# A change to a kernel

A Trainium2 kernel in raw Bass. Each change is traced through the code before it is run; then its result is given, and at the end why.

## The inputs

The reference program's inputs, by name, type and shape:

~~~text
x: float32 [100000, 128]
src: int32 [25000]
dst: int32 [25000]
edge_attr_16: float32 [25000, 16]
edge_attr_64: float32 [25000, 64]
L0_gnn_W: float32 [128, 256]
L0_gnn_b: float32 [128]
L1_gnn_Wl: float32 [128, 128]
L1_gnn_bl: float32 [128]
L1_gnn_Wr: float32 [128, 128]
L1_gnn_br: float32 [128]
L1_gnn_att: float32 [128]
L1_gnn_bias: float32 [128]
L2_gnn_W_sim: float32 [128, 64]
L2_gnn_b_sim: float32 [64]
L2_gnn_w_vec: float32 [64, 1]
L2_gnn_b_vec: float32 [1]
L2_gnn_W1: float32 [128, 64]
L2_gnn_b1: float32 [64]
L2_gnn_W2: float32 [64, 128]
L2_gnn_b2: float32 [128]
L3_gnn_global_state: float32 [64]
L3_gnn_msg_w1: float32 [256, 128]
L3_gnn_msg_b1: float32 [128]
L3_gnn_msg_w2: float32 [128, 128]
L3_gnn_msg_b2: float32 [128]
L3_gnn_upd_w1: float32 [320, 128]
L3_gnn_upd_b1: float32 [128]
L3_gnn_upd_w2: float32 [128, 128]
L3_gnn_upd_b2: float32 [128]
L3_gnn_ln_gamma: float32 [128]
L3_gnn_ln_beta: float32 [128]
~~~

## The kernel

This version passes the check below. Parts that the changes do not touch are left out, as marked.

~~~python
import concourse.bass as bass
from concourse import mybir
from contextlib import ExitStack
F32 = mybir.dt.float32
I32 = mybir.dt.int32
BF16 = mybir.dt.bfloat16
ALU = mybir.AluOpType
ACT = mybir.ActivationFunctionType
AX = mybir.AxisListType
P = 128
D = 128
K = 4
# ... lines 13 to 15 left out
ALL = 5
# ... lines 17 to 68 left out
def await_step(eng, due, u, step_done):
    eng.wait_ge(step_done[(u - 1) % 2], due + (2 - u % 2) * ALL)
def await_step_but_one(eng, due, u, step_done):
    if not (isinstance(due, int) and due == 0):
        eng.wait_ge(step_done[u % 2], due + u % 2 * ALL)
def tiles(buf):
    return [buf[:, k * P:(k + 1) * P] for k in range(K)]
def build(nc, v, out):
# ... lines 77 to 81 left out
    with ctx:
        def sb(name, shape, dt=F32):
            return ctx.enter_context(nc.sbuf_tensor(name, shape, dt))
# ... lines 85 to 88 left out
        sp_waited, pool_checked, act_waited, pe_entered = (
            sem(n) for n in ("sp_waited", "pool_checked", "act_waited", "pe_entered"))
        table_loaded = sem("table_loaded")
        table_loads = [0]
        def load_root_table(act):
            table_loads[0] += 1
            act.activation(inverse_root[:], var[1][:], ACT.Sqrt).then_inc(table_loaded, 1)
# ... lines 96 to 98 left out
        tables = [dram(f"state_{n}", (N, D)) for n in (1, 2, 3)]
# ... lines 100 to 104 left out
        dst2 = dram("dst_state_2", (GROUPS * G, D))
        dst_readout = dram("dst_readout", (GROUPS * G, D))
        edge_x = [dram(f"x_at_{n}", (GROUPS * 2 * P, G // 2)) for n in ("src", "dst")]
        readout = dram("readout", (N + 2 * G, D))
        MASKS = ("goes_on", "restart", "is_first", "restart_back", "holds")
        mask_rows = {m: dram(m, (GROUPS, G)) for m in (*MASKS, "source")}
        RING = 79
        arena = sb("arena", [P, RING * G])
        bank = [ctx.enter_context(nc.psum_tensor(f"bank{i}", [P, G], F32)) for i in range(8)]
        class Rings:
# ... lines 115 to 121 left out
            def wide(self, n):
# ... lines 123 to 141 left out
        for name in ("L0_b", "bl", "br", "bias", "b_vec", "msg_b1", "msg_b2", "upd_b1", "bl_br", "bl_bias",
# ... lines 143 to 152 left out
        wide = {}
        for name in ("gamma", "beta"):
            wide[name] = sb("n_" + name, [P, G])
# ... lines 156 to 169 left out
        gap, spread, gap2, shift = (sb(n, [P, 3 * K]) for n in ("gap", "spread", "gap2", "shift"))
        root, inverse_root, square, product, factor = (
            sb(n, [P, 3 * K]) for n in ("root", "inverse_root", "square", "product", "factor"))
        mean2, var, rstd = ([sb(f"{n}{i}", [P, 3 * K]) for i in range(2)] for n in ("mean2", "var", "rstd"))
        def prepare():
# ... lines 175 to 189 left out
            neighbour = [sb(f"dst_{n}", [P, GROUPS * K], I32) for n in ("before", "next")]
            differs = [scratch(P, GROUPS * K) for i in range(2)]
            mask = {m: arena[0:GROUPS, (i + 1) * G:(i + 2) * G] for i, m in enumerate((*MASKS, "source"))}
            r = {n: scratch(96, P) for n in ("bl", "bias", "upd_b2")}
# ... lines 194 to 203 left out
            pieces = [
# ... lines 205 to 207 left out
                (w["msg1x"][:], v["L3_gnn_msg_w1"][0:D, :]), (w["msg1e"][:], v["L3_gnn_msg_w1"][D:D + H, :]),
                (w["msg1g"][:], v["L3_gnn_msg_w1"][D + H:D + 2 * H, :]), (w["msg2"][:], v["L3_gnn_msg_w2"]),
                (w["upd1x"][:], v["L3_gnn_upd_w1"][0:D, :]), (w["upd1a"][:], v["L3_gnn_upd_w1"][D:2 * D, :]),
                (w["upd1g"][:], v["L3_gnn_upd_w1"][2 * D:2 * D + H, :]), (w["upd2"][:], v["L3_gnn_upd_w2"]),
                (col["L0_b"][:], as_col(v["L0_gnn_b"])), (col["bl"][:], as_col(v["L1_gnn_bl"])),
                (col["br"][:], as_col(v["L1_gnn_br"])), (col["bias"][:], as_col(v["L1_gnn_bias"])),
# ... lines 214 to 219 left out
                (r["bias"][:], as_row(v["L1_gnn_bias"]).to_broadcast([96, P])),
# ... lines 221 to 227 left out
            with nc.Block() as block:
# ... lines 229 to 251 left out
                def _(dve):
# ... lines 253 to 263 left out
                    for i in range(2):
                        dve.memset(mean2[i][:], 0.0)
                        dve.memset(var[i][:], 1.0)
# ... lines 267 to 277 left out
                    dve.tensor_tensor(col["bl_bias"][:], col["bl"][:], col["bias"][:], ALU.add)
                    for k in range(K):
                        at = slice(k * P, (k + 1) * P)
                        dve.tensor_copy(wide["gamma"][:, at], raw_gamma[:])
                        dve.tensor_copy(wide["beta"][:, at], raw_beta[:])
                    dve.tensor_tensor(bias_row["xl_bias"][:], r["bl"][:], r["bias"][:], ALU.add)
# ... lines 284 to 287 left out
                    dve.tensor_scalar(row_mean[:], row_mean[:], -1.0 / D, None, ALU.mult)
# ... lines 289 to 370 left out
        def ln_stats(dve, buf, at):
            for k, tile in enumerate(tiles(buf)):
                dve.bn_stats(stats[:, at * K + k, :], tile)
        def ln_means(dve, n, u):
            dve.tensor_tensor(gap[:, 0:n], stats[:, 0:n, 1], stats[:, 0:n, 4], ALU.subtract)
            dve.scalar_tensor_tensor(spread[:, 0:n], stats[:, 0:n, 2], D * EPS, stats[:, 0:n, 5], ALU.add, ALU.add)
# ... lines 377 to 379 left out
        def ln_sum(dve, n, u):
            return dve.scalar_tensor_tensor(var[u % 2][:, 0:n], spread[:, 0:n], 1.0 / D, gap2[:, 0:n], ALU.mult,
# ... lines 382 to 389 left out
        def ln_power(pool, n, u):
            return pool.tensor_tensor(rstd[u % 2][:, 0:n], var[(u - 1) % 2][:, 0:n], half_neg[:, 0:n], ALU.pow)
        def ln_root(act, n, u, root_ready):
            act.activation(root[:, 0:n], var[(u - 1) % 2][:, 0:n], ACT.Sqrt).then_inc(root_ready, ALL)
# ... lines 394 to 398 left out
        def ln_newton_3(dve, n, u):
            dve.tensor_tensor(product[:, 0:n], square[:, 0:n], var[(u - 1) % 2][:, 0:n], ALU.mult)
        def ln_newton_4(dve, n):
            dve.tensor_scalar(factor[:, 0:n], product[:, 0:n], -0.5, 1.5, ALU.mult, ALU.add)
        def ln_newton_5(dve, n, u):
            return dve.tensor_tensor(rstd[u % 2][:, 0:n], inverse_root[:, 0:n], factor[:, 0:n], ALU.mult)
        def ln_shift(dve, n, u, ago=2):
            made = dve.scalar_tensor_tensor(shift[:, 0:n], mean2[(u - ago) % 2][:, 0:n], -0.5,
# ... lines 407 to 409 left out
        def ln_apply(eng, to, of, at, u, ago=2):
            for k in range(K):
                c = at * K + k
                last = eng.tensor_scalar(tiles(to)[k], tiles(of)[k], rstd[(u - ago + 1) % 2][:, c:c + 1],
                                         shift[:, c:c + 1], ALU.mult, ALU.add)
            return last
        def ln_apply_act(act, to, of, at, u, ago=2):
            for k in range(K):
                c = at * K + k
                last = act.activation(tiles(to)[k], tiles(of)[k], ACT.Identity, bias=shift[:, c:c + 1],
                                      scale=rstd[(u - ago + 1) % 2][:, c:c + 1])
            return last
        def turn(pe, to, of, width=D):
# ... lines 423 to 434 left out
        def sp_program(sp, step_done, name, groups, loads, stores, steps, first_full, end_full, freed=(), stores_first=False):
# ... lines 436 to 447 left out
            def body(t, u):
                await_step(sp, t * ALL, u, step_done)
# ... lines 450 to 475 left out
        def pool_program(pool, step_done, name, groups, gathers, scatter, steps, first_full, end_full, norms=0,
# ... lines 477 to 500 left out
            def body(t, u):
                if ahead:
                    await_step_but_one(pool, t * ALL, u, step_done)
                else:
                    await_step(pool, t * ALL, u, step_done)
                pool.sem_inc(pool_checked, 1)
# ... lines 507 to 516 left out
                if scatter and (not isinstance(t, int) or 0 <= t - at_lag < groups):
# ... lines 518 to 524 left out
                    else:
                        scattered.wait(pool, (u - 1) % 2)
                        pool.sem_inc(pool_checked, 1)
# ... lines 528 to 537 left out
                pool.sem_inc(pool_checked, 1)
# ... lines 539 to 547 left out
            if first_copies[0]:
                pool.wait_ge(indexed, first_copies[0])
                pool.sem_inc(pool_checked, 1)
# ... lines 551 to 586 left out
        def load_edges(table, width=D):
# ... lines 588 to 596 left out
        def pass_nodes_a():
            assert WIDE_GROUPS == 2 * GROUPS
            W = 2 * K
            new = Rings()
            edge_rows_at = [(i % 2, buf) for i, buf in enumerate(new(4))]
            x, x1, x2, y1 = (new.wide(4) for _ in range(4))
            x1t, hr = (new.wide(2) for _ in range(2))
# ... lines 604 to 606 left out
            var_ready, root_ready = sem("na_var"), sem("na_root")
# ... lines 608 to 610 left out
            C = 2 * W
            n_stats = sb("na_stats", [P, C, 6])
            n_gap, n_spread, n_gap2, n_var, n_root, n_inverse, n_product, n_factor, early = (
                sb(f"na_{n}", [P, C]) for n in ("gap", "spread", "gap2", "var_sum", "root_of", "inverse", "product",
                                                "factor", "early_shift"))
            n_mean2, n_rstd, shifts = ([sb(f"na_{n}{i}", [P, C]) for i in range(2)]
# ... lines 617 to 631 left out
            with nc.Block() as block:
                @block.sync
                def _(sp):
# ... lines 635 to 637 left out
                    sp_program(sp, step_done, "na", WIDE_GROUPS, [(0, x, load_wide(v["x"]))],
                               [(3, x1, load_wide(tables[0])), (8, x2, load_wide(tables[1])),
# ... lines 640 to 643 left out
                def _(pool):
                    pool.sem_inc(step_done[1], 2)
                    copies = [0, 0]
                    def body(t, u):
                        await_step(pool, t * ALL, u, step_done)
                        if not isinstance(t, int) or t < WIDE_GROUPS:
# ... lines 650 to 653 left out
                            pool.sem_inc(pool_checked, 1)
# ... lines 655 to 675 left out
                def _(act):
                    act.sem_inc(step_done[1], 2)
                    def norm_tile(to, of, k, at, u):
                        c = at * W + k
                        return act.activation(tiles_of(to)[k], tiles_of(of)[k], ACT.Identity,
                                              bias=shifts[(u - 1) % 2][:, c:c + 1],
                                              scale=n_rstd[(u - 1) % 2][:, c:c + 1])
                    def body(t, u, on):
                        await_step(act, t, u, step_done)
# ... lines 685 to 690 left out
                        act.wait_ge(var_ready, t + ALL)
                        act.activation(n_root[:], n_var[:], ACT.Sqrt).then_inc(root_ready, ALL)
                        if on(7):
                            for k in range(W):
                                norm_tile(x2[(u - 7) % 4], y1[(u - 7) % 4], k, 1, u)
# ... lines 696 to 712 left out
                def _(dve):
# ... lines 714 to 716 left out
                    def body(t, u, on):
                        await_step(dve, t, u, step_done)
                        if on(2):
                            for k in range(ON_ACT, W):
                                last = dve.tensor_scalar(tiles_of(x1[(u - 2) % 4])[k], tiles_of(x[(u - 2) % 4])[k],
                                                         n_rstd[(u - 1) % 2][:, k:k + 1],
                                                         shifts[(u - 1) % 2][:, k:k + 1], ALU.mult, ALU.add)
                            last.then_inc(x_read_dve, ALL)
                        else:
                            dve.sem_inc(x_read_dve, ALL)
                        dve.scalar_tensor_tensor(n_gap2[:], n_gap[:], 0.25, n_gap[:], ALU.mult, ALU.mult)
                        dve.drain()
                        dve.scalar_tensor_tensor(n_var[:], n_spread[:], 1.0 / D, n_gap2[:], ALU.mult,
                                                 ALU.add).then_inc(var_ready, ALL)
                        if on(5):
                            for i in range(2):
                                dve.tensor_tensor(half(y1[(u - 5) % 4], i), half(hr[(u - 1) % 2], i),
                                                  b_lin[(u - 1) % 2][i][:], ALU.add)
                        if on(0):
                            stat(x[u % 4], 0)
                        dve.wait_ge(root_ready, t + ALL)
                        dve.reciprocal(n_inverse[:], n_root[:])
                        dve.drain()
                        dve.tensor_tensor(n_product[:], n_var[:], n_inverse[:], ALU.mult)
                        dve.scalar_tensor_tensor(early[:], n_mean2[(u - 1) % 2][:], -0.5, n_inverse[:],
                                                 ALU.mult, ALU.mult)
                        if on(5):
                            stat(y1[(u - 5) % 4], 1)
                        dve.drain()
                        dve.scalar_tensor_tensor(n_factor[:], n_product[:], -0.5, n_inverse[:], ALU.mult, ALU.mult)
                        dve.tensor_tensor(n_gap[:], n_stats[:, :, 1], n_stats[:, :, 4], ALU.subtract)
                        dve.scalar_tensor_tensor(n_spread[:], n_stats[:, :, 2], D * EPS, n_stats[:, :, 5], ALU.add,
                                                 ALU.add)
                        dve.tensor_tensor(n_mean2[u % 2][:], n_stats[:, :, 1], n_stats[:, :, 4], ALU.add)
                        dve.drain()
                        dve.scalar_tensor_tensor(n_rstd[u % 2][:], n_factor[:], 1.5, n_inverse[:], ALU.add, ALU.mult)
                        dve.scalar_tensor_tensor(shifts[u % 2][:], n_factor[:], 1.5, early[:], ALU.add,
                                                 ALU.mult).then_inc(step_done[u % 2], 2)
                    for i in range(2):
                        dve.memset(shifts[i][:], 0.0)
                        dve.memset(n_mean2[i][:], 0.0)
                        dve.memset(n_rstd[i][:], 1.0)
                    dve.memset(n_gap[:], 0.0)
                    dve.memset(n_spread[:], float(D))
                    dve.memset(n_stats[:], 1.0)
                    dve.drain()
                    dve.sem_inc(step_done[1], 2)
                    ramped(dve, body, WIDE_GROUPS, STEPS, *RANGE)
                @block.tensor
                def _(pe):
                    pe.sem_inc(step_done[1], 2)
                    def body(t, u, on):
                        await_step(pe, t, u, step_done)
                        if on(3):
                            turn(pe, b_x1t[0], half(x1[(u - 3) % 4], 0)).then_inc(x1t_out, FIRST_HALF)
                            turn(pe, b_x1t[1], half(x1[(u - 3) % 4], 1)).then_inc(x1t_out, ALL - FIRST_HALF)
                        else:
                            pe.sem_inc(x1t_out, ALL)
                        if on(4):
                            natural_product(pe, b_h[0], half(x1t[(u - 1) % 2], 0), w["Wl"],
                                            row["xl_bias"]).then_inc(h_out, FIRST_HALF)
                            natural_product(pe, b_h[1], half(x1t[(u - 1) % 2], 1), w["Wl"],
                                            row["xl_bias"]).then_inc(h_out, ALL - FIRST_HALF)
                            for i in range(2):
                                last = natural_product(pe, b_lin[u % 2][i], half(x1t[(u - 1) % 2], i), w["Wlin"],
                                                       row["xl_bias_lin"])
                            last.then_inc(step_done[u % 2], 2)
                        else:
                            pe.sem_inc(h_out, ALL)
                            pe.drain()
                            pe.sem_inc(step_done[u % 2], 2)
                    ramped(pe, body, WIDE_GROUPS, STEPS, *RANGE)
        def pass_nodes_b():
# ... lines 790 to 796 stand in the diff
                bank[0], bank[1], bank[2], bank[3], bank[4], bank[5], bank[6:8])
            C = 3 * K
            used = [0]
            def small(n):
                used[0] += n
                return b_small[:, used[0] - n:used[0]]
            stats_p = small(C * 6).rearrange("p (c s) -> p c s", s=6)
            gap_p, gap2_p, inverse_p = (small(C) for _ in range(3))
            mean2_p = [small(K) for _ in range(2)]
            gamma_p = small(P)
            HALF = K // 2
            step_done = engines_done("nb")
            readt_out, act1_out, x3t_out, u_out = (
                sem(f"nb_{n}") for n in ("readout_turned", "prompt1_done", "x3_turned", "upd1_done"))
            shift_ready, normed, scaled, half_scaled, x3_read, prompt_read, var_ready, root_ready = (
                sem(f"nb_{n}") for n in ("shift", "normed", "scaled", "half_scaled", "x3_read", "prompt_read", "var",
                                         "root"))
            LAST = 15
            STEPS = NODE_GROUPS + LAST
            RANGE = full_range(NODE_GROUPS, LAST, 3)
            def place_dst_rows(buf, step):
                return buf, dst_readout[bass.ds(step * P, P), :]
            with nc.Block() as block:
                @block.sync
                def _(sp):
                    sp_program(sp, step_done, "nb", NODE_GROUPS,
                               [(0, read, load_rows(readout)), (3, x2, load_rows(tables[1]))],
                               [(6, x3, load_rows(tables[2])), (15, res, load_rows(out)),
                                (2, tiles(dst_rows), place_dst_rows)], STEPS, *RANGE)
                @block.gpsimd
                def _(pool):
                    pool.sem_inc(step_done[1], 2)
# ... lines 829 to 838 stand in the diff
                        if on(11):
                            for k in range(HALF, K):
                                last = pool.tensor_scalar(tiles(n4)[k], tiles(y4[(u - 11) % 4])[k],
                                                          rstd[(u - 1) % 2][:, K + k:K + k + 1], zero_col[:], ALU.mult,
                                                          ALU.add)
                            last.then_inc(normed, ALL)
                        else:
                            pool.sem_inc(normed, ALL)
                        if not isinstance(t, int) or t < NODE_GROUPS:
                            pool.wait_ge(indexed, copies[0] + copies[1])
                            pool.sem_inc(pool_checked, 1)
                            pool.indirect_dma_start(
                                out=tiles(dst_rows)[u], out_offset=None, in_=readout,
                                in_offset=bass.IndirectOffsetOnAxis(ap=index_now[0][:, u:u + 1],
# ... lines 853 to 859 stand in the diff
                        gathered.wait(pool, (u - 1) % 2)
                        pool.sem_inc(pool_checked, 1)
# ... lines 862 to 868 stand in the diff
                            pool.sem_inc(step_done[u % 2], 2)
                    first, last = RANGE
                    def within(t):
                        return lambda lag: 0 <= t - lag < NODE_GROUPS
                    for t in range(first):
                        body(t, t % UNROLL, within(t))
                    with pool.Fori(first, last - UNROLL + 1, UNROLL) as i:
                        gathered.enter(i, first)
                        copies[1] = i - first
                        for u in range(UNROLL):
                            body(i + u, u, lambda lag: True)
                    gathered.leave((last - first) // UNROLL)
                    copies[0] += last - first - UNROLL
                    copies[1] = 0
                    for t in range(last, STEPS):
                        body(t, t % UNROLL, within(t))
                @block.scalar
                def _(act):
                    act.sem_inc(step_done[1], 2)
                    def body(t, u, on):
                        await_step(act, t, u, step_done)
                        if on(0):
                            act.wait_ge(readt_out, t + ALL)
                            act.activation(readt[u % 2], b_readt[:], ACT.Copy)
                        if on(6):
                            act.wait_ge(x3t_out, t + ALL)
                            act.activation(x3t[u % 2], b_x3t[:], ACT.Copy)
                        act.wait_ge(var_ready, t + ALL)
                        act.activation(root[:], var[0][:], ACT.Sqrt).then_inc(root_ready, ALL)
                        if on(5):
                            act.wait_ge(x3_read, t + ALL)
                            for k in range(K):
                                act.activation(tiles(x3[(u - 5) % 4])[k], tiles(y2[(u - 5) % 4])[k], ACT.Copy,
                                               scale=rstd[(u - 1) % 2][:, k:k + 1])
                        if on(1):
                            act.wait_ge(act1_out, t + ALL)
                            act.activation(act1[u % 2][0:H, :], b_act1[0:H, :], ACT.Relu, bias=col["b1"][:])
                        if on(7):
                            act.wait_ge(u_out, t + ALL)
                            act.activation(h3[u % 2], b_u[:], ACT.Relu, bias=col["upd_c_node"][:])
                        act.wait_ge(shift_ready, t + ALL)
                        act.sem_inc(act_waited, 1)
                        if on(14):
# ... lines 912 to 918 stand in the diff
                            act.drain()
                            act.sem_inc(step_done[u % 2], 2)
                    load_root_table(act)
                    ramped(act, body, NODE_GROUPS, STEPS, *RANGE)
                @block.vector
                def _(dve):
                    dve.memset(b_small[:, 0:used[0] - P], 1.0)
                    dve.memset(gap[:], 0.0)
                    dve.memset(spread[:], 1.0)
                    dve.tensor_copy(gamma_p, wide["gamma"][:, 0:P])
                    for i in range(2):
                        dve.memset(act1[i][H:H + 1, :], 1.0)
                    dve.drain()
                    dve.sem_inc(step_done[1], 2)
                    def stat(buf, at):
# ... lines 934 to 973 stand in the diff
                        dve.scalar_tensor_tensor(factor[:], product[:], -0.5, inverse_p, ALU.mult, ALU.mult)
                        dve.tensor_copy(stats[:], stats_p)
                        dve.drain()
                        dve.tensor_tensor(gap_p, stats_p[:, :, 1], stats[:, :, 4], ALU.subtract)
                        dve.tensor_tensor(gap[:], stats_p[:, :, 1], stats[:, :, 4], ALU.subtract)
                        dve.scalar_tensor_tensor(spread[:], stats_p[:, :, 2], D * EPS, stats[:, :, 5], ALU.add, ALU.add)
                        dve.tensor_tensor(mean2_p[u % 2], stats_p[:, 2 * K:C, 1], stats[:, 2 * K:C, 4], ALU.add)
                        dve.scalar_tensor_tensor(rstd[u % 2][:, 0:C], factor[:], 1.5, inverse_p, ALU.add,
                                                 ALU.mult).then_inc(step_done[u % 2], 2)
                    ramped(dve, body, NODE_GROUPS, STEPS, *RANGE)
                @block.tensor
                def _(pe):
                    pe.sem_inc(step_done[1], 2)
                    def body(t, u, on):
                        await_step(pe, t, u, step_done)
                        if on(0):
                            turn(pe, b_readt, read[u % 4]).then_inc(readt_out, ALL)
                        else:
                            pe.sem_inc(readt_out, ALL)
                        if on(6):
                            turn(pe, b_x3t, x3[(u - 6) % 4]).then_inc(x3t_out, ALL)
                        else:
                            pe.sem_inc(x3t_out, ALL)
                        if on(1):
                            pe.matmul(b_act1[0:H, :], w["W1"][:], readt[(u - 1) % 2], start=True,
                                      stop=True).then_inc(act1_out, ALL)
                        else:
                            pe.sem_inc(act1_out, ALL)
                        if on(7):
                            pe.matmul(b_u[:], w["upd1x"][:], x3t[(u - 1) % 2], start=True,
                                      stop=True).then_inc(u_out, ALL)
                        else:
                            pe.sem_inc(u_out, ALL)
                        pe.wait_ge(prompt_read, t + ALL)
                        if on(2):
                            for k in range(K):
                                pe.matmul(b_prompt[:, k * P:(k + 1) * P],
                                          act1[(u - 1) % 2][0:H + 1, k * P:(k + 1) * P], w["W2"][:], start=True,
                                          stop=True)
                        if on(8):
                            natural_product(pe, b_delta[u % 2], h3[(u - 1) % 2], w["upd2"],
                                            row["upd_b2"]).then_inc(step_done[u % 2], 2)
                        else:
                            pe.drain()
                            pe.sem_inc(step_done[u % 2], 2)
                    ramped(pe, body, NODE_GROUPS, STEPS, *RANGE)
        def pass_l0():
            new = Rings()
            xs, xd, run, d1, d1t, yn, is_first = (new(4) for _ in range(7))
            xst, xdt, own, yt = (new(2) for _ in range(4))
            b_xs, b_xd, b_nbr, b_self, b_y, b_d1 = bank[0], bank[1], bank[2:4], bank[4], bank[5], bank[6]
            step_done = engines_done("l0")
            xs_out, xd_out, self_out, y_out, d1_out = (
                sem(f"l0_{n}") for n in ("src_turned", "dst_turned", "self_done", "sum_turned", "state_turned"))
            var_ready, root_ready = sem("l0_var"), sem("l0_root")
            shift_c = [sb(f"l0_shift{i}", [P, K]) for i in range(2)]
            early = sb("l0_early_shift", [P, K])
            STEPS = GROUPS + 8
            RANGE = full_range(GROUPS, 8)
            with nc.Block() as block:
                @block.sync
                def _(sp):
                    sp_program(sp, step_done, "l0", GROUPS,
                               [(0, xs, from_end(load_edge_x(edge_x[0]))), (0, xd, from_end(load_edge_x(edge_x[1]))),
                                (2, restart, from_end(load_mask("restart_back"))),
# ... lines 1039 to 1045 left out
                def _(act):
# ... lines 1047 to 1049 left out
                    def body(t, u, on):
                        due = t * ALL
                        await_step(act, due, u, step_done)
                        act.sem_inc(act_waited, 1)
                        copy_next_indexes(act, t, u, GROUPS, put=put_from_end, put_lag=8)
                        if on(6):
                            for k in range(K):
                                act.activation(tiles(d1[(u - 6) % 4])[k], tiles(yn[(u - 6) % 4])[k], ACT.Identity,
                                               bias=shift_c[(u - 1) % 2][:, k:k + 1],
# ... lines 1059 to 1064 left out
                        act.wait_ge(var_ready, due + ALL)
                        act.activation(root[:, 0:K], var[0][:, 0:K], ACT.Sqrt).then_inc(root_ready, ALL)
                        if on(1):
                            act.wait_ge(self_out, due + ALL)
                            act.activation(own[u % 2], b_self[:], ACT.Identity, bias=col["L0_b"][:])
# ... lines 1070 to 1078 left out
                def _(dve):
# ... lines 1080 to 1082 left out
                    dve.memset(spread[:], float(D))
                    dve.drain()
                    dve.sem_inc(step_done[1], 2)
                    def body(t, u, on):
                        await_step(dve, t, u, step_done)
                        dve.scalar_tensor_tensor(gap2[:, 0:K], gap[:, 0:K], 0.25, gap[:, 0:K], ALU.mult, ALU.mult)
                        dve.drain()
                        dve.scalar_tensor_tensor(var[0][:, 0:K], spread[:, 0:K], 1.0 / D, gap2[:, 0:K], ALU.mult,
                                                 ALU.add).then_inc(var_ready, ALL)
# ... lines 1092 to 1100 left out
                        dve.tensor_tensor(product[:, 0:K], var[0][:, 0:K], inverse_root[:, 0:K], ALU.mult)
# ... lines 1102 to 1110 left out
                        dve.scalar_tensor_tensor(factor[:, 0:K], product[:, 0:K], -0.5, inverse_root[:, 0:K],
# ... lines 1112 to 1119 left out
                def _(pe):
                    pe.sem_inc(step_done[1], 2)
                    def body(t, u, on):
                        await_step(pe, t, u, step_done)
# ... lines 1124 to 1149 left out
        KEPT = GROUPS
        def kept(b):
            return arena[:, bass.ds(b * G, G)]
        def pass_l1_logits():
            new = Rings(KEPT, RING)
            xs, goes_on, d1_first, d1t = (new(4) for _ in range(4))
            pair, own, pair_leaky, own_leaky = (new(2) for _ in range(4))
            rows = new(4)
# ... lines 1158 to 1167 left out
            with nc.Block() as block:
# ... lines 1169 to 1179 left out
                def _(act):
                    act.sem_inc(step_done[1], 2)
                    def body(t, u, on):
                        due = t * ALL
                        await_step(act, due, u, step_done)
                        act.sem_inc(act_waited, 1)
                        copy_next_indexes(act, t, u, GROUPS, (src_index,))
                        if on(2):
                            act.activation(pair[u % 2], b_pair[(u - 1) % 2][:], ACT.Identity, bias=col["bl_br"][:])
                            act.activation(own[u % 2], b_own[(u - 1) % 2][:], ACT.Identity, bias=col["bl_br"][:])
# ... lines 1190 to 1202 left out
                def _(dve):
# ... lines 1204 to 1206 left out
                    def body(t, u, on):
                        await_step(dve, t, u, step_done)
# ... lines 1209 to 1221 left out
                def _(pe):
                    pe.sem_inc(step_done[1], 2)
                    def body(t, u, on):
                        due = t * ALL
                        await_step(pe, due, u, step_done)
# ... lines 1227 to 1244 left out
        def pass_l1_softmax():
            new = Rings(KEPT, RING)
            names = ("pair", "own", "goes_on", "restart", "holds", "largest", "p", "p_own", "z", "ends", "inverse",
                     "ones", "count")
            r = {n: new(1)[0][0:GROUPS, :] for n in names}
            at = new(1)[0]
# ... lines 1251 to 1356 left out
        def pass_l1_sums():
            new = Rings(KEPT, RING)
            goes_on, share, share_own, d1t, yn, d2 = (new(4) for _ in range(6))
            summed, out = (new(2) for _ in range(2))
            b_h, b_y = bank[0:2], bank[2:6]
            step_done = engines_done("l1c")
            h_out, leaky_out, var_ready, root_ready, yn_ready = (
                sem(f"l1c_{n}") for n in ("product_done", "leaky_done", "var", "root", "sum_copied"))
# ... lines 1365 to 1370 left out
            with nc.Block() as block:
# ... lines 1372 to 1382 left out
                def _(act):
                    act.sem_inc(step_done[1], 2)
                    def body(t, u, on):
                        due = t * ALL
                        await_step(act, due, u, step_done)
# ... lines 1388 to 1393 left out
                        act.wait_ge(var_ready, due + ALL)
                        act.activation(root[:, 0:K], var[0][:, 0:K], ACT.Sqrt).then_inc(root_ready, ALL)
                        act.wait_ge(h_out, due + ALL)
                        if on(1):
                            act.activation(out[(u - 1) % 2], b_h[(u - 1) % 2][:], ACT.Identity, bias=col["bl_bias"][:])
                        else:
                            act.activation(root[:, K:2 * K], var[1][:, 0:K], ACT.Copy)
                        if on(5):
                            for k in range(K):
                                last = act.activation(tiles(d2[(u - 5) % 4])[k], tiles(yn[(u - 5) % 4])[k], ACT.Identity,
                                                      bias=shift_c[(u - 1) % 2][:, k:k + 1],
# ... lines 1405 to 1412 left out
                def _(dve):
# ... lines 1414 to 1417 left out
                    dve.memset(spread[:], float(D))
                    dve.drain()
                    dve.sem_inc(step_done[1], 2)
                    def body(t, u, on):
                        await_step(dve, t * ALL, u, step_done)
# ... lines 1423 to 1432 left out
                        dve.scalar_tensor_tensor(var[0][:, 0:K], spread[:, 0:K], 1.0 / D, gap2[:, 0:K], ALU.mult,
                                                 ALU.add).then_inc(var_ready, ALL)
# ... lines 1435 to 1440 left out
                        dve.tensor_tensor(product[:, 0:K], var[0][:, 0:K], inverse_root[:, 0:K], ALU.mult)
# ... lines 1442 to 1447 left out
                        dve.scalar_tensor_tensor(factor[:, 0:K], product[:, 0:K], -0.5, inverse_root[:, 0:K],
# ... lines 1449 to 1457 left out
                def _(pe):
                    pe.sem_inc(step_done[1], 2)
                    def body(t, u, on):
                        await_step(pe, t, u, step_done)
                        if on(1):
# ... lines 1463 to 1467 left out
                            for k in range(K):
                                pe.matmul(tiles(b_y[(u - 1) % 4])[k], tiles(d1t[(u - 1) % 4])[k], ident[:],
# ... lines 1470 to 1473 left out
                        if on(2):
                            for k in range(K):
                                last = pe.matmul(tiles(b_y[(u - 2) % 4])[k], tiles(out[u % 2])[k], ident[:],
# ... lines 1477 to 1482 left out
        def pass_l2():
            new = Rings()
            rows, holds, held, source, summed = (new(4) for _ in range(5))
            hidden, msg = (new(2) for _ in range(2))
            at = new(2 * K)
            same = [at[0:K], at[K:2 * K]]
            unused = new(K)
            ends = new(1)[0]
# ... lines 1491 to 1496 left out
            with nc.Block() as block:
# ... lines 1498 to 1508 left out
                def _(act):
# ... lines 1510 to 1512 left out
                    def body(t, u, on):
                        due = t * ALL
                        await_step(act, due, u, step_done)
                        act.sem_inc(act_waited, 1)
                        copy_next_indexes(act, t, u, GROUPS, put=put_from_end, put_lag=0)
                        if on(2):
                            act.wait_ge(hidden_out, due + ALL)
                            act.activation(hidden[u % 2][0:H, :], b_hidden[0:H, :], ACT.Tanh, bias=col["b_sim"][:])
                        if on(4):
                            act.wait_ge(back_out, due + ALL)
                            for k in range(K):
                                act.activation(tiles(msg[u % 2])[k], tiles(b_back)[k], ACT.Copy,
                                               scale=gate[(u - 1) % 2][:, k:k + 1])
                        if on(3):
                            act.wait_ge(gate_out, due + ALL)
                            act.activation(gate[u % 2][:], b_gate[:, 0:K], ACT.Sigmoid, bias=col["b_vec"][:])
# ... lines 1529 to 1536 left out
                def _(dve):
# ... lines 1538 to 1541 left out
                    def body(t, u, on):
                        await_step(dve, t * ALL, u, step_done)
# ... lines 1544 to 1574 left out
                def _(pe):
                    pe.sem_inc(step_done[1], 2)
                    def body(t, u, on):
                        await_step(pe, t, u, step_done)
# ... lines 1579 to 1597 left out
                        if on(5):
                            for m in range(K):
                                for k in range(K):
                                    last = pe.matmul(tiles(b_sum)[m], tiles(same[(u - 1) % 2][k])[m],
                                                     tiles(msg[(u - 1) % 2])[k], start=k == 0, stop=k == K - 1)
# ... lines 1603 to 1609 left out
        def pass_l3():
            new = Rings(0, RING)
            xs, attr, read, d2, goes_on, inverse, total, mean, y2, x3, x3b, y4, y5, res = (new(4) for _ in range(14))
            readt, act1, xst, attrt, x3t, m1, h = (new(2) for _ in range(7))
            scaled_n = new(1)[0]
            b_xs, b_msg1, b_turned, b_mlp, b_prompt, b_delta = bank[0], bank[1], bank[2], bank[3], bank[4], bank[6:8]
            step_done = engines_done("l3")
            xs_out, attr_out, attr_free, read_out, read_free, x3_out, act1_out, act1_free, m1_out, u_out, prompt_read = (
                sem(f"l3_{n}") for n in ("src_turned", "attr_turned", "attr_copied", "readout_turned", "readout_copied",
                                         "x3_turned", "prompt1_done", "prompt1_copied", "msg1_done", "upd1_done",
                                         "prompt_read"))
            x3_read, var_ready, root_ready = (
                sem(f"l3_{n}") for n in ("x3_read", "var", "root"))
            C = 3 * K
# ... lines 1624 to 1629 left out
            with nc.Block() as block:
# ... lines 1631 to 1641 left out
                def _(act):
                    act.sem_inc(step_done[1], 2)
                    def body(t, u, on):
                        due = t * ALL
                        await_step(act, due, u, step_done)
# ... lines 1647 to 1658 left out
                        if on(1):
                            act.wait_ge(act1_out, due + ALL)
                            act.activation(act1[(u - 1) % 2][0:H, :], b_mlp[0:H, :], ACT.Relu,
                                           bias=col["b1"][:]).then_inc(act1_free, ALL)
                        else:
                            act.sem_inc(act1_free, ALL)
                        act.wait_ge(var_ready, due + ALL)
                        act.activation(root[:], var[0][:], ACT.Sqrt).then_inc(root_ready, ALL)
# ... lines 1667 to 1669 left out
                        if on(1):
                            act.wait_ge(m1_out, due + ALL)
                            act.activation(m1[(u - 1) % 2], b_msg1[:], ACT.Relu, bias=col["msg_c"][:])
                        if on(5):
                            act.wait_ge(x3_read, due + ALL)
                            for k in range(K):
                                act.activation(tiles(x3[(u - 5) % 4])[k], tiles(y2[(u - 5) % 4])[k], ACT.Copy,
                                               scale=rstd[(u - 1) % 2][:, k:k + 1])
                        if on(13):
                            for k in range(K):
                                act.activation(tiles(res[(u - 13) % 4])[k], tiles(y5[(u - 13) % 4])[k], ACT.Identity,
                                               bias=shift5[(u - 1) % 2][:, k:k + 1],
                                               scale=rstd[(u - 1) % 2][:, 2 * K + k:2 * K + k + 1])
                        if on(7):
                            act.wait_ge(u_out, due + ALL)
                            act.activation(h[(u - 7) % 2], b_mlp[:], ACT.Relu, bias=col["upd_c_edge"][:])
# ... lines 1686 to 1690 left out
                def _(dve):
# ... lines 1692 to 1696 left out
                    dve.memset(spread[:], float(D))
# ... lines 1698 to 1700 left out
                    def body(t, u, on):
                        await_step(dve, t, u, step_done)
                        if on(3):
                            dve.scalar_tensor_tensor(y2[(u - 3) % 4], d2[(u - 3) % 4], 2.0, b_prompt[:], ALU.mult,
                                                     ALU.add).then_inc(prompt_read, ALL)
                        else:
                            dve.sem_inc(prompt_read, ALL)
                        dve.scalar_tensor_tensor(gap2[:], gap[:], 0.25, gap[:], ALU.mult, ALU.mult)
                        if on(9):
                            dve.tensor_tensor(y4[(u - 9) % 4], x3[(u - 9) % 4], b_delta[(u - 1) % 2][:],
                                              ALU.add).then_inc(x3_read, ALL)
                        else:
                            dve.sem_inc(x3_read, ALL)
                        dve.drain()
                        dve.scalar_tensor_tensor(var[0][:], spread[:], 1.0 / D, gap2[:], ALU.mult,
                                                 ALU.add).then_inc(var_ready, ALL)
                        if on(11):
                            for k in range(K):
                                dve.scalar_tensor_tensor(
                                    tiles(scaled_n)[k], tiles(y4[(u - 11) % 4])[k],
                                    rstd[(u - 1) % 2][:, K + k:K + k + 1], wide["gamma"][:, 0:P], ALU.mult, ALU.mult)
# ... lines 1722 to 1726 left out
                        if on(8):
                            dve.tensor_tensor(x3b[(u - 8) % 4], x3[(u - 8) % 4], wide["beta"][:], ALU.add)
                        dve.drain()
                        if on(11):
                            dve.tensor_tensor(y5[(u - 11) % 4], scaled_n, x3b[(u - 11) % 4], ALU.add)
                        dve.wait_ge(root_ready, t + ALL)
                        dve.reciprocal(inverse_root[:], root[:])
                        if on(3):
                            ln_stats(dve, y2[(u - 3) % 4], 0)
                        if on(9):
                            ln_stats(dve, y4[(u - 9) % 4], 1)
                        dve.drain()
                        dve.tensor_tensor(product[:], var[0][:], inverse_root[:], ALU.mult)
                        dve.scalar_tensor_tensor(early[:], mean2[(u - 1) % 2][:, 2 * K:C], -0.5, inverse_root[:, 2 * K:C],
                                                 ALU.mult, ALU.mult)
                        if on(11):
                            ln_stats(dve, y5[(u - 11) % 4], 2)
                        dve.drain()
                        dve.scalar_tensor_tensor(factor[:], product[:], -0.5, inverse_root[:], ALU.mult, ALU.mult)
# ... lines 1746 to 1752 left out
                def _(pe):
                    pe.sem_inc(step_done[1], 2)
                    def body(t, u, on):
                        await_step(pe, t, u, step_done)
# ... lines 1757 to 1769 left out
                        if on(6):
                            turn(pe, b_turned, x3[(u - 6) % 4]).then_inc(x3_out, ALL)
# ... lines 1772 to 1787 left out
                        pe.wait_ge(prompt_read, t + ALL)
                        if on(2):
                            for k in range(K):
                                pe.matmul(b_prompt[:, k * P:(k + 1) * P], act1[u % 2][0:H + 1, k * P:(k + 1) * P],
                                          w["W2"][:], start=True, stop=True)
                        if on(8):
                            natural_product(pe, b_delta[u % 2], h[u % 2], w["upd2"],
# ... lines 1795 to 1848 left out
~~~

## The check

Each version is built for the chip and then run in the instruction-level simulator with its race detector on. The run must end, and the outputs must be finite and agree with the reference within bounds. A version can fail by a data race, a semaphore race, a deadlock, NaN or inf, wrong values, a read of memory that it has not written, or a refusal by the build. The simulator fills memory that was never written with NaN and refuses most reads of bytes that still belong to an earlier tile.

## Change 1, to the kernel above

~~~diff
--- before.py
+++ after.py
@@ -790,7 +790,9 @@
             new = Rings()
             read, x2, y2, x3, x3b, y4, y5, res = (new(4) for _ in range(8))
             readt, act1, x3t, h3 = (new(2) for _ in range(4))
-            n4, scaled_n, dst_rows = (new(1)[0] for _ in range(3))
+            n4, dst_rows = (new(1)[0] for _ in range(2))
+            scaled_n = new(2)
+            shifts = [sb(f"nb_shift{i}", [P, K]) for i in range(2)]
             indexed = sem("nb_index_copied")
             gathered = Tally(pair("nb_gathered"), 1)
             b_readt, b_act1, b_prompt, b_small, b_x3t, b_u, b_delta = (
@@ -829,10 +831,13 @@
                     copies = [0, 0]
                     def body(t, u, on):
                         due = t * ALL
-                        await_step(pool, due, u, step_done)
+                        pool.drain()
+                        await_step_but_one(pool, due, u, step_done)
                         pool.sem_inc(pool_checked, 1)
                         if on(8):
                             pool.tensor_tensor(x3b[(u - 8) % 4], x3[(u - 8) % 4], wide["beta"][:], ALU.add)
+                        await_step(pool, due, u, step_done)
+                        pool.sem_inc(pool_checked, 1)
                         if not isinstance(t, int) or t < NODE_GROUPS:
                             pool.tensor_copy(index_now[0][:, u:u + 1], dst_index[:, bass.ds(t, 1)]).then_inc(indexed, 1)
                             copies[0] += 1
@@ -853,7 +858,7 @@
                                                                     axis=0)).then_inc(gathered.add(u % 2), 16)
                         if on(11):
                             pool.wait_ge(normed, due + ALL)
-                            pool.tensor_tensor(scaled_n[:, HALF * P:], n4[:, HALF * P:], wide["gamma"][:, HALF * P:],
+                            pool.tensor_tensor(scaled_n[u % 2][:, HALF * P:], n4[:, HALF * P:], wide["gamma"][:, HALF * P:],
                                                ALU.mult).then_inc(scaled, ALL)
                         else:
                             pool.sem_inc(scaled, ALL)
@@ -862,7 +867,7 @@
                         if on(11):
                             pool.wait_ge(half_scaled, due + ALL)
                             pool.wait_ge(scaled, due + ALL)
-                            pool.tensor_tensor(y5[(u - 11) % 4], scaled_n, x3b[(u - 11) % 4],
+                            pool.tensor_tensor(y5[(u - 11) % 4], scaled_n[u % 2], x3b[(u - 11) % 4],
                                                ALU.add).then_inc(step_done[u % 2], 2)
                         else:
                             pool.drain()
@@ -912,7 +917,7 @@
                             for k in range(K):
                                 c = 2 * K + k
                                 last = act.activation(tiles(res[(u - 14) % 4])[k], tiles(y5[(u - 14) % 4])[k],
-                                                      ACT.Identity, bias=shift[:, k:k + 1],
+                                                      ACT.Identity, bias=shifts[u % 2][:, k:k + 1],
                                                       scale=rstd[(u - 1) % 2][:, c:c + 1])
                             last.then_inc(step_done[u % 2], 2)
                         else:
@@ -934,40 +939,42 @@
                         for k, tile in enumerate(tiles(buf)):
                             dve.bn_stats(stats_p[:, at * K + k, :], tile)
                     def body(t, u, on):
-                        await_step(dve, t, u, step_done)
-                        if on(3):
-                            dve.scalar_tensor_tensor(y2[(u - 3) % 4], x2[(u - 3) % 4], 2.0, b_prompt[:],
-                                                     ALU.mult, ALU.add).then_inc(prompt_read, ALL)
-                        else:
-                            dve.sem_inc(prompt_read, ALL)
+                        dve.drain()
+                        await_step_but_one(dve, t, u, step_done)
                         dve.scalar_tensor_tensor(gap2_p, gap_p, 0.25, gap[:], ALU.mult, ALU.mult)
-                        if on(9):
-                            dve.tensor_tensor(y4[(u - 9) % 4], x3[(u - 9) % 4], b_delta[(u - 1) % 2][:],
-                                              ALU.add).then_inc(x3_read, ALL)
-                        else:
-                            dve.sem_inc(x3_read, ALL)
-                        dve.drain()
-                        dve.scalar_tensor_tensor(var[0][:], spread[:], 1.0 / D, gap2_p, ALU.mult,
-                                                 ALU.add).then_inc(var_ready, ALL)
-                        dve.scalar_tensor_tensor(shift[:, 0:K], mean2_p[u % 2], -0.5,
+                        dve.scalar_tensor_tensor(shifts[u % 2][:], mean2_p[u % 2], -0.5,
                                                  rstd[(u - 1) % 2][:, 2 * K:C], ALU.mult,
                                                  ALU.mult).then_inc(shift_ready, ALL)
                         if on(11):
                             for k in range(HALF):
                                 last = dve.scalar_tensor_tensor(
-                                    tiles(scaled_n)[k], tiles(y4[(u - 11) % 4])[k],
+                                    tiles(scaled_n[u % 2])[k], tiles(y4[(u - 11) % 4])[k],
                                     rstd[(u - 1) % 2][:, K + k:K + k + 1], gamma_p, ALU.mult, ALU.mult)
                             last.then_inc(half_scaled, ALL)
                         else:
                             dve.sem_inc(half_scaled, ALL)
+                        dve.drain()
+                        dve.scalar_tensor_tensor(var[0][:], spread[:], 1.0 / D, gap2_p, ALU.mult,
+                                                 ALU.add).then_inc(var_ready, ALL)
+                        await_step(dve, t, u, step_done)
+                        if on(3):
+                            dve.scalar_tensor_tensor(y2[(u - 3) % 4], x2[(u - 3) % 4], 2.0, b_prompt[:],
+                                                     ALU.mult, ALU.add).then_inc(prompt_read, ALL)
+                        else:
+                            dve.sem_inc(prompt_read, ALL)
+                        if on(9):
+                            dve.tensor_tensor(y4[(u - 9) % 4], x3[(u - 9) % 4], b_delta[(u - 1) % 2][:],
+                                              ALU.add).then_inc(x3_read, ALL)
+                        else:
+                            dve.sem_inc(x3_read, ALL)
                         if on(12):
                             stat(y5[(u - 12) % 4], 2)
                         dve.wait_ge(root_ready, t + ALL)
                         dve.reciprocal(inverse_p, root[:])
+                        dve.drain()
+                        dve.tensor_tensor(product[:], var[0][:], inverse_p, ALU.mult)
                         if on(3):
                             stat(y2[(u - 3) % 4], 0)
-                        dve.drain()
-                        dve.tensor_tensor(product[:], var[0][:], inverse_p, ALU.mult)
                         if on(9):
                             stat(y4[(u - 9) % 4], 1)
                         dve.drain()
~~~

### Trace

1. The diff in order.
 - Allocation: `scaled_n` becomes a pair from `new(2)`, `n4, dst_rows` stay single, and `shifts` is two new SBUF tensors of [P, 4] fp32.
 - Pool head: a `pool.drain()`, then `await_step_but_one`, the `x3b` add, then `await_step` and one more `pool_checked` increment.
 - Pool scale and sum: `scaled_n[u % 2]`.
 - ACT: the bias comes from `shifts[u % 2]`.
 - DVE: `gap2_p`, `shifts`, the `scaled_n` half and `var[0]` now precede `await_step`. `y2` and `y4` follow it. `product` moves ahead of the `y2` statistics.

2. Space. Ring slots before: 8*4 + 4*2 + 3 = 43; after: 32 + 8 + 2 + 2 = 44 of `RING = 79`. The bounds of `Rings()` are left out. `pass_nodes_a` takes `new(4)`, four `wide(4)` and two `wide(2)` from the same `Rings()`. If a wide buffer is two slots, as `W = 2 * K` implies, that is 4 + 32 + 8 = 44. The new tensors add 32 bytes per partition. Nothing printed refuses this.

3. The two waits by number. `ALL = 5`, and five engines give 2 each, so a finished step adds 10 to one parity.
 - `await_step` at t=0 needs step_done[1] >= 10 (entry increments), at t=1 step_done[0] >= 10 (step 0), at t=2 step_done[1] >= 20 (step 1).
 - `await_step_but_one` skips t=0. At t=1 it needs step_done[1] >= 10 (entry), at t=2 step_done[0] >= 10 (step 0), at t=3 step_done[1] >= 20 (step 1).

 So ahead of the second wait, step t knows that step t-2 is finished everywhere. Could a step t increment stand in for a missing step t-2 one? An engine reaches its step t increment only past `await_step(t)`, which needs step t-1 from all, which needs step t-2 from all. The threshold is already met by then.

4. DVE `gap2_p` and `var[0]`. `gap_p`, `gap` and `spread` are written by DVE late in step t-1, and the new leading `dve.drain()` finishes them. The Trainium skill says VectorE's ordinary pipeline flush is not a visibility fence between dependent operations; here explicit drains stand on both edges, the second between `gap2_p` and `var[0]`. Does ACT still read `var[0]` for step t-1? It reads it in the `Sqrt` whose completion increments `root_ready`, and DVE passed `dve.wait_ge(root_ready, t + ALL)` in step t-1. DVE's own `product` read is drained. ACT's preload reads `var[1]`, not `var[0]`. No reader is left behind.

5. DVE `shifts[u % 2]`. It reads `mean2_p[u % 2]` from step t-2 and `rstd[(u - 1) % 2]` from step t-1, both DVE's own and drained; these are the same indices as before. ACT reads `shifts[u % 2]` at step t after `act.wait_ge(shift_ready, t + ALL)`, so the first read, at t=14, has DVE's t=14 write behind it. The former contents were read by ACT at t-2, which is finished. ACT in step t-1 may still be reading: that is `shifts[(u - 1) % 2]`, the other tensor. The bias operand remains a [P, 1] SBUF column.

6. Does the early `shift_ready` make a semaphore race? ACT at step 3 waits for 20. DVE's steps 0 to 3 give exactly 20, and step 4 may raise it to 25 before ACT looks. All increments come from one engine, and the next body begins with a drain, so reaching 20 always includes step 3's write. The wait cannot be met by a different set. `half_scaled` has the same form, including the change from `last.then_inc` to `dve.sem_inc` when `on(11)` ends, which the leading drain orders.

7. DVE half of `scaled_n[u % 2]`. Input `y4[(u - 11) % 4]` was written by DVE at step t-2; `rstd[(u - 1) % 2]` is its own. The slot's last reader is Pool's sum at t-2, finished. At t=12, Pool may be summing t=11 from `scaled_n[1]` while DVE writes `scaled_n[0]`. At t=13 DVE reuses `scaled_n[1]` only after step 11. With the old single buffer the move would have collided; the pair closes it. Pool writes columns from 256 on, DVE 0 to 255.

8. Pool `x3b`. `x3[(u - 8) % 4]` holds item t-8, written by ACT at lag 5, thus at step t-3. At t=8: item 0 from step 5; step 6 is known finished. ACT in step t-1=7 writes item 2, slot 2, while Pool reads slot 0. Slot 0 is rewritten with item 4 at step 9, which needs Pool's step 8. The destination slot held item t-12, last read by Pool's sum at t-1. Is that read over? The Trainium skill warns that consecutive Pool instructions are no barrier between Q7 cores, but the partitions coincide, and `pool.drain()` stands before the add. The reader of item t-8 is the sum three steps later. Ordered.

9. Rest of Pool. `await_step` returns before `index_now`, `n4`, the gather and the sum. `n4` needs `rstd` of DVE's step t-1 and `y4` of step t-2: both covered. The sum waits for `half_scaled` and `scaled`. `y5[(u - 11) % 4]` replaces item t-15, read by ACT at t-1: covered.

10. DVE after `await_step`. `y2` reads `b_prompt`, which PE wrote at t-1; PE rewrites it only after `prompt_read`, still attached to that read. `y4` reads `b_delta[(u - 1) % 2]` while PE writes the other bank, and releases ACT's overwrite of the `x3` slot through `x3_read`. `stat(y5[(u - 12) % 4], 2)` takes Pool's step t-1 result, now covered. Both `y2` and `y4` lie before the drain after `reciprocal`, and their statistics after it. `inverse_p` is drained before `product`, and `product` and `stats_p` before `factor` and the copy. `b_small` is touched by DVE alone.

11. Cycles. Pre-await DVE work needs only step t-2. ACT's order is `var_ready`, root, `x3_read`, `shift_ready`; DVE gives `var_ready`, passes `await_step`, gives `x3_read`, then waits for root. PE's `prompt_read` comes from DVE before that root wait. No step t-1 completion needs a step t increment. No cycle forms, in the ramp or in the last steps, where the `sem_inc` branches replace the attached increments.

12. Weighing. No certain fault appears. What remains is unprinted: the ring bounds and the total SBUF use, with 32 bytes of growth. The riskiest new access is DVE writing `scaled_n` while Pool still sums the previous step, closed by `scaled_n[u % 2]` with `await_step_but_one(dve, t, u, step_done)`. The forecast is that the version passes.

Verdict before the run: it passes the check (chance of passing: 87 in 100).

### Result

The version passed the check. It also gave the right result on a Trainium2 chip.

## Why change 1 passed

A near version failed with a data race:

~~~text
RaceCondition: Single-core race (core 0)
READ(bank3) without proper synchronization with prior op WRITE(bank3) which is DVE instruction #6284, but this READ is only synchronized with DVE instructions through #6283.
Prior Instruction I-14030 : DVE TensorTensor out=[dt.float32@bank3_set+72:[[512, 128], [1, 12]]] in=[dt.float32@bank3_set+1:[[512, 128], [6, 12]], dt.float32@stats_set+4:[[72, 128], [6, 12]]] op=AluOpType.subtract 
[cut]
~~~

From that version to this one:

~~~diff
--- before.py
+++ after.py
@@ -832,4 +832,5 @@
                     def body(t, u, on):
                         due = t * ALL
+                        pool.drain()
                         await_step_but_one(pool, due, u, step_done)
                         pool.sem_inc(pool_checked, 1)
@@ -939,4 +940,5 @@
                             dve.bn_stats(stats_p[:, at * K + k, :], tile)
                     def body(t, u, on):
+                        dve.drain()
                         await_step_but_one(dve, t, u, step_done)
                         dve.scalar_tensor_tensor(gap2_p, gap_p, 0.25, gap[:], ALU.mult, ALU.mult)
@@ -970,8 +972,8 @@
                         dve.wait_ge(root_ready, t + ALL)
                         dve.reciprocal(inverse_p, root[:])
+                        dve.drain()
+                        dve.tensor_tensor(product[:], var[0][:], inverse_p, ALU.mult)
                         if on(3):
                             stat(y2[(u - 3) % 4], 0)
-                        dve.drain()
-                        dve.tensor_tensor(product[:], var[0][:], inverse_p, ALU.mult)
                         if on(9):
                             stat(y4[(u - 9) % 4], 1)
~~~

The easiest break is at the top of DVE's body. `gap2_p` now reads `gap_p` and `gap` behind `await_step_but_one`, which proves only step t-2 finished, while DVE itself wrote both late in step t-1. The new leading `dve.drain()` completes those writes first.

The near version lacks that drain. Its message names a bank3 write at offset 72. `b_small` is `bank[3]`, and `stats_p` takes 12*6 = 72 columns, so the write is `gap_p`. The reader is cut from the message, but the printed code reads `gap_p` only in the `gap2_p` operation, so the reader is the next step's `gap2_p`. Synchronization through #6283 stops one instruction short of write #6284.

In the starting kernel `await_step` stood first. It waits for step t-1's `step_done`, including DVE's own increment on the later `rstd` operation, and that protected the same read. Moving the arithmetic ahead of this wait removed the protection; the drain supplies it again.

The rule is from the skill: DVE's per-instruction flush is no fence for a same-engine read-after-write. The message enforces the same rule. A second drain still separates `gap2_p` from `var[0]`, and paired `scaled_n` and `shifts` keep early writes off buffers that step t-1 still reads.

The trace in hindsight. The forecast was right. Step 4 decided it: `gap_p`, `gap` and `spread` are step t-1 writes, and the leading `dve.drain()` finishes them before the weaker wait lets `gap2_p` start. That is the place where the near version failed, although step 12 named `scaled_n` as the riskiest access instead.

The recounts agree: 43 and 44 slots, thresholds 10, 10, 20, and a `shift_ready` count of 20 after DVE's step 3 (four increments of 5).

Step 2 rested on the left-out `Rings` body and bounds, and step 3 on SP's increments, which are also left out. The passing run settles the doubt about space and bounds for the simulator build, and the chip run gave the right result.

To carry over. When work moves from behind a wait on the previous step to behind a wait on the step before that, list the engine's own previous-step writes that it reads, since the stronger wait may have ordered them too. On VectorE such a read needs its own drain or semaphore wait.
